# Causal and distance attention with a routed top-2 mixture of feed-forward experts

A Trainium2 kernel in raw Bass, and a series of changes to it. Each change is traced through the code, then its result is given.

The kernel applies causal multi-head attention, distance-based attention and a top-2 mixture of feed-forward experts to two batches of 2048 rows that stay in `pr.x`. In `mixture`, 128 steps (2 batches, 4 chunks, 2 experts, 8 column tiles) run through the tensor engine's `up`, a Gelu on the scalar engine, a gated split into `hh` and `hl` on the vector engine, and the tensor engine's `down`, which trails `up` by `LAG` steps. Column turns, routing sums, logits, spread gates and turned biases all share the single PSUM bank `side`. The list `before` prepares batch 0, and `beside(n)` gives extra work after step `n`; the tensor, scalar and vector engines walk the same lists, and each performs the kinds for which it has a branch. Inside the block, only semaphore counts order the engines against each other.

## The inputs

The reference program's inputs, by name, type and shape:

~~~text
L0_attn_a_x: float32 [2, 2048, 256]
L0_attn_b_Wq: float32 [256, 256]
L0_attn_b_bq: float32 [256]
L0_attn_b_Wk: float32 [256, 256]
L0_attn_b_bk: float32 [256]
L0_attn_b_Wv: float32 [256, 256]
L0_attn_b_bv: float32 [256]
L0_attn_b_Wo: float32 [256, 256]
L0_attn_b_bo: float32 [256]
L0_ffn_Wr: float32 [256, 8]
L0_ffn_W1: float32 [8, 256, 1024]
L0_ffn_b1: float32 [8, 1024]
L0_ffn_W2: float32 [8, 1024, 256]
L0_ffn_b2: float32 [8, 256]
~~~

## The kernel

This version passes the check below. Parts that the changes do not touch are left out, as marked.

~~~python
from contextlib import ExitStack
import numpy as np
import concourse.bass as bass
from concourse import mybir
F32 = mybir.dt.float32
F32R = mybir.dt.float32r
F16 = mybir.dt.float16
U32 = mybir.dt.uint32
I32 = mybir.dt.int32
ALU = mybir.AluOpType
ACT = mybir.ActivationFunctionType
AX = mybir.AxisListType
P = 128
EPS = 1e-5
NB, S, D = 2, 2048, 256
TILES = S // P
CHUNK = 512
CHUNKS = S // CHUNK
TPC = CHUNK // P
KD = D // P
HEADS, HD = 16, 16
PAIRS = HEADS // 2
GROUPS = HEADS // 4
E, F = 8, 1024
FT = F // P
TOPK = 2
class Program:
    def __init__(self, nc, ctx, args):
        self.nc, self.stage_sems = nc, []
        self.s_out = nc.alloc_semaphore(name="out_stored")
# ... lines 31 to 45 left out
    def sb(self, ctx):
        return lambda name, shape, dt: ctx.enter_context(self.nc.sbuf_tensor(name, shape, dt))
    def ps(self, ctx):
        return lambda name, shape, dt: ctx.enter_context(self.nc.psum_tensor(name, shape, dt))
    def sems(self, stage, *names):
        made = [self.nc.alloc_semaphore(name=f"{stage}_{n}") for n in names]
        self.stage_sems += made
        return made
    def end_stage(self):
        self.nc.clear_and_free_semaphores(self.stage_sems)
        self.nc.all_engine_barrier()
        self.stage_sems = []
class Norm:
    CHAIN = 11
    def __init__(self, pr, st, b):
        self.pr, self.b = pr, b
        self.s_stats, self.s_aggr, self.s_chain = pr.sems(st, f"stats{b}", f"aggr{b}", f"newton{b}")
    def stats(self, dve, t):
        dve.bn_stats(self.pr.stats[:, t, :], self.pr.x[:, self.b * TILES + t, :]).then_inc(self.s_stats, 1)
    def rest(self, dve):
        pr, b = self.pr, self.b
        for t in range(TILES):
            dve.wait_ge(self.s_stats, t + 1)
            dve.bn_aggr(pr.mv[:, b, t, :], pr.stats[:, t, :]).then_inc(self.s_aggr, 1)
        dve.wait_ge(self.s_aggr, TILES)
        v, y, a, c = pr.vare[:], pr.rstd[:, b, :], pr.newton[:, 0, :], pr.newton[:, 1, :]
        dve.tensor_scalar(v, pr.mv[:, b, :, 1], EPS, None, ALU.add).then_inc(self.s_chain, 1)
        dve.wait_ge(self.s_chain, 1)
        dve.tensor_scalar(y.bitcast(I32), v.bitcast(I32), -0.5, float(0x5F3759DF), ALU.mult, ALU.add)\
           .then_inc(self.s_chain, 1)
        for i in range(3):
            dve.wait_ge(self.s_chain, 3 * i + 2)
            dve.scalar_tensor_tensor(out=a, in0=v, scalar=-0.5, in1=y, op0=ALU.mult, op1=ALU.mult).then_inc(self.s_chain, 1)
            dve.wait_ge(self.s_chain, 3 * i + 3)
            dve.tensor_tensor(c, a, y, ALU.mult).then_inc(self.s_chain, 1)
            dve.wait_ge(self.s_chain, 3 * i + 4)
            dve.scalar_tensor_tensor(out=y, in0=c, scalar=1.5, in1=y, op0=ALU.add, op1=ALU.mult).then_inc(self.s_chain, 1)
        dve.wait_ge(self.s_chain, self.CHAIN)
    def whole(self, dve):
        for t in range(TILES):
            self.stats(dve, t)
        self.rest(dve)
def setup(pr):
    nc = pr.nc
    s_x, s_w, s_zero, s_made, s_turned = pr.sems("setup", "x", "w", "zero", "made", "turned")
    with ExitStack() as ctx:
# ... lines 92 to 95 left out
        def _(pe):
            pe.wait_ge(s_w, 5 * 16)
            pe.wait_ge(s_made, 3)
            pe.transpose(bias_cols[:], bias_rows[:], pr.ident[0:4 * KD, 0:4 * KD]).then_inc(s_turned, 1)
        @block.vector
        def _(dve):
            dve.wait_ge(s_turned, 1)
            dve.tensor_copy(pr.bias_b[:].rearrange("p i k -> p (i k)"), bias_cols[:])
        @block.sync
        def _(sp):
            for i in range(8):
                n = NB * TILES // 8
                sp.dma_start(pr.x[:, n * i:n * i + n, :], pr.x_d.rearrange("b (t p) d -> p (b t) d", p=P)[:, n * i:n * i + n, :])\
                    .then_inc(s_x, 16)
            sp.wait_ge(s_x, 8 * 16)
            sp.wait_ge(s_w, 5 * 16)
        @block.scalar
        def _(act):
            act.dma_start(pr.wr[:], pr.Wr.rearrange("(k p) e -> p k e", p=P)).then_inc(s_w, 16)
            for i, v in enumerate((pr.bq, pr.bk, pr.bv, pr.bo)):
                act.dma_start(bias_rows[KD * i:KD * i + KD, :], v.rearrange("(k p) -> k p", p=P)).then_inc(s_w, 16)
        @block.gpsimd
        def _(pool):
            pool.memset(pr.ident[:], 0.0).then_inc(s_zero, 1)
            pool.memset(pr.ident16[:], 0.0).then_inc(s_zero, 1)
            pool.memset(pr.ones[:], 1.0).then_inc(s_made, 1)
            pool.wait_ge(s_zero, 2)
            for m in (pr.ident, pr.ident16):
                pool.affine_select(out=m[:], in_=m[:], compare_op=ALU.not_equal, fill=1.0, base=0,
                                   pattern=[[-1, P]], channel_multiplier=1).then_inc(s_made, 1)
def head_attention(pr, b):
    nc, x = pr.nc, pr.x
    st = f"a{b}"
    with ExitStack() as ctx:
# ... lines 130 to 133 left out
        ZR = 3
        split_m = sb(f"{st}_split_m", [P, ZR, HEADS, 2, 2, HD], F16)
        split_f = sb(f"{st}_split_f", [P, ZR, HEADS, 2, 2, HD], F16)
        UR = 4
# ... lines 138 to 141 left out
        SR = 3
# ... lines 143 to 162 left out
        def span(c, kt):
            skip = max(0, kt - TPC * c) * P
            return skip, CHUNK - skip
        with nc.Block() as block:
# ... lines 167 to 207 left out
            def _(act):
                for t in range(TILES + 2):
                    if t < TILES:
                        act.wait_ge(s_xn, t + 1)
                        if t >= ZR:
                            act.wait_ge(s_tmov, t - ZR + 1)
                            act.wait_ge(s_tfix, t - ZR + 1)
                        twice = values[:, t, :, 0:HD].unsqueeze(2).to_broadcast([P, HEADS, 2, HD])
                        act.activation(split_m[:, t % ZR, :, :, 0, :], twice, ACT.Copy).then_inc(s_hi, 1)
                        act.activation(split_f[:, t % ZR, :, 0, :, :], twice, ACT.Copy).then_inc(s_hi, 1)
                    if t >= 2:
                        u = t - 2
                        act.wait_ge(s_tmov, u + 1)
                        act.activation(moving[:, :, u * P:(u + 1) * P],
                                       turned[:, u % 3, :].rearrange("p (r n) -> p r n", r=PAIRS), ACT.Copy).then_inc(s_emov, 1)
                for n, (c, g, kt) in enumerate(steps):
                    skip, w = span(c, kt)
                    for a in range(2):
                        u = 2 * n + a
                        act.wait_ge(s_scores, u + 1)
                        if u >= UR:
                            act.wait_ge(s_pv, (u - UR) // 2 + 1)
                        act.activation(probs[:, u % UR, :, 0:w], scores[:, 2 * (u % SR):2 * (u % SR) + 2, 0:w], ACT.Exp,
                                       scale=HD ** -0.5).then_inc(s_exp, 1)
            @block.gpsimd
            def _(pool):
                pool.memset(values[:, :, :, HD:32], 1.0).then_inc(s_zero, 1)
                for t in range(TILES):
                    pool.wait_ge(s_hi, 2 * t + 2)
                    twice = values[:, t, :, 0:HD].unsqueeze(2).to_broadcast([P, HEADS, 2, HD])
                    pool.tensor_tensor(split_f[:, t % ZR, :, 1, :, :], twice, split_f[:, t % ZR, :, 0, :, :],
                                       ALU.subtract).then_inc(s_lo_f, 1)
                for u in masked:
                    pool.wait_ge(s_exp, u + 1)
                    tri = probs[:, u % UR, :, 0:P]
                    pool.affine_select(out=tri, in_=tri, compare_op=ALU.is_ge, fill=0.0, base=0,
                                       pattern=[[0, 2], [1, P]], channel_multiplier=-1).then_inc(s_mask, 1)
            @block.tensor
            def _(pe):
                for t in range(TILES):
# ... lines 248 to 253 left out
                    for split, bank, turned_tile in ((split_m, t % 3, s_tmov), (split_f, 3 + t % 3, s_tfix)):
                        for r in range(PAIRS):
                            mm = pe.transpose(turned[:, bank, r * P:(r + 1) * P],
                                              split[:, t % ZR, 2 * r:2 * r + 2].rearrange("p a i j e -> p (a i j e)"),
                                              pr.ident16[:])
# ... lines 259 to 264 left out
                def products(n):
                    c, g, kt = steps[n]
                    i = c * GROUPS + g
                    skip, w = span(c, kt)
                    if kt == 0 and i >= 2:
                        pe.wait_ge(s_added, i - 1)
                    pe.wait_ge(s_exp, 2 * n + 2)
# ... lines 272 to 281 left out
                turned_groups = 0
                for n, (c, g, kt) in enumerate(steps):
                    skip, w = span(c, kt)
                    q0 = c * CHUNK + skip
# ... lines 286 to 294 left out
                    if n >= 1:
                        products(n - 1)
                    if turned_groups < len(group_end) and n == group_end[turned_groups] + 2:
                        turn_out(turned_groups)
                        turned_groups += 1
                products(len(steps) - 1)
                for i in range(turned_groups, len(group_end)):
                    turn_out(i)
class NormedColumns:
    RING = 4
    def __init__(self, pr, st, sb, banks):
        self.pr, self.banks = pr, banks
        self.xn = sb(f"{st}_xn", [P, self.RING, D], F32)
        self.hi = sb(f"{st}_xhi", [P, KD, S], F32R)
        self.lo = sb(f"{st}_xlo", [P, KD, S], F32R)
        self.s_xn, self.s_turn, self.s_hi, self.s_lo = pr.sems(st, "xn", "turn", "xhi", "xlo")
    def bank(self, use):
        return self.banks[use % len(self.banks)].rearrange("p (k n) -> p k n", k=KD)
    def norm(self, dve, use, b, pair):
        if use >= self.RING // 2:
            dve.wait_ge(self.s_turn, use - self.RING // 2 + 1)
        for i in range(2):
            t = 2 * pair + i
            dve.tensor_scalar(self.xn[:, (2 * use + i) % self.RING, :], self.pr.x[:, b * TILES + t, :],
                              self.pr.mv[:, b, t, 0:1], self.pr.rstd[:, b, t:t + 1], ALU.subtract, ALU.mult)\
               .then_inc(self.s_xn, 1)
    def turn(self, pe, use):
        n = len(self.banks)
        if use >= n:
            pe.wait_ge(self.s_lo, use - n + 1)
        pe.wait_ge(self.s_xn, 2 * use + 2)
        for i in range(2):
            for k in range(KD):
                mm = pe.transpose(self.bank(use)[:, k, i * P:(i + 1) * P],
                                  self.xn[:, (2 * use + i) % self.RING, k * P:(k + 1) * P], self.pr.ident[:])
        mm.then_inc(self.s_turn, 1)
    def high(self, act, use, pair):
        act.wait_ge(self.s_turn, use + 1)
        act.activation(self.hi[:, :, 2 * P * pair:2 * P * (pair + 1)], self.bank(use), ACT.Copy).then_inc(self.s_hi, 1)
    def low(self, dve, use, pair):
        dve.wait_ge(self.s_hi, use + 1)
        cols = slice(2 * P * pair, 2 * P * (pair + 1))
        dve.tensor_tensor(self.lo[:, :, cols], self.bank(use), self.hi[:, :, cols].bitcast(F32), ALU.subtract)\
           .then_inc(self.s_lo, 1)
def split_product(pe, out, fixed_hi, fixed_lo, moving_hi, moving_lo, first, last):
    pe.matmul(out, fixed_hi, moving_hi, start=first, stop=False)
    pe.matmul(out, fixed_hi, moving_lo, start=False, stop=False)
    return pe.matmul(out, fixed_lo, moving_hi, start=False, stop=last)
# ... lines 343 to 354 left out
    def vector(dve, c, half):
        n = c * (TPC // 2) + half
        dve.wait_ge(s_turned, n + 1)
        xv = pr.x[:, b * TILES + c * TPC + 2 * half:b * TILES + c * TPC + 2 * half + 2, :]
        dve.tensor_tensor(xv, xv, turn_bank[:].rearrange("p (t d) -> p t d", t=2), ALU.add).then_inc(s_added, 1)
    return tensor, vector, s_turned, s_added
def mixture(pr, layer):
    nc = pr.nc
    st = f"f{layer}"
    with ExitStack() as ctx:
        sb, ps = pr.sb(ctx), pr.ps(ctx)
        raw1 = sb(f"{st}_raw1", [P, TOPK, KD, F], F32)
        raw2 = sb(f"{st}_raw2", [P, TOPK, FT, D], F32)
        w1h = sb(f"{st}_w1h", [P, TOPK, KD, F], F32R)
        w1l = sb(f"{st}_w1l", [P, TOPK, KD, F], F32R)
        w2h = sb(f"{st}_w2h", [P, TOPK, FT, D], F32R)
        w2l = sb(f"{st}_w2l", [P, TOPK, FT, D], F32R)
        HR, LAG = 4, 3
        gel = sb(f"{st}_gelu", [P, HR, CHUNK], F32)
        hh = sb(f"{st}_hh", [P, HR, CHUNK], F32R)
        hl = sb(f"{st}_hl", [P, HR, CHUNK], F32R)
        ysb = sb(f"{st}_y", [P, KD, CHUNK], F32)
        xp = sb(f"{st}_xp", [P, 4, D], F32)
        BR = TOPK * (FT + KD)
        brow = sb(f"{st}_brow", [BR, P], F32)
        bcol = sb(f"{st}_bcol", [P, NB, BR], F32)
        b2w = sb(f"{st}_b2w", [P, NB, 2, KD], F32)
        pooled = sb(f"{st}_pooled", [P, KD], F32)
        logits = sb(f"{st}_logits", [1, E], F32)
        best = sb(f"{st}_best", [1, 8], F32)
        best_i = sb(f"{st}_best_i", [1, NB, 8], U32)
        gate = sb(f"{st}_gate", [1, 8], F32)
        gates = sb(f"{st}_gates", [P, NB, TOPK], F32)
        hps = ps(f"{st}_h", [P, 2, CHUNK], F32)
        yps = ps(f"{st}_ypsum", [P, 2 * KD, CHUNK], F32)
        misc = ps(f"{st}_misc", [P, CHUNK], F32)
        side = ps(f"{st}_side", [P, CHUNK], F32)
        cols = NormedColumns(pr, st, sb, [side[:]])
        norms = {b: Norm(pr, st, b) for b in range(NB)}
        (s_xp, s_sum, s_pooled, s_logit, s_logits, s_best, s_besti, s_diff, s_tanh, s_gate, s_spread, s_gates,
         s_b2w, s_bturn, s_bcol) = pr.sems(
            st, "xp", "sum", "pooled", "logit", "logits", "best", "besti", "diff", "tanh", "gate", "spread", "gates",
            "b2w", "bturn", "bcol")
        s_braw, s_wh, s_wl, s_h, s_gelu, s_hh, s_hl, s_used, s_y = pr.sems(
            st, "braw", "wh", "wl", "h", "gelu", "hh", "hl", "used", "y")
        s_raw = pr.sems(st, "raw1_0", "raw2_0", "raw1_1", "raw2_1")
        add_tensor, add_vector, s_rturned, s_added = add_columns(pr, st, misc)
        CS = TOPK * FT
        BS = CHUNKS * CS
        steps = [(q, c, e, j) for q in range(NB) for c in range(CHUNKS) for e in range(TOPK) for j in range(FT)]
        WP = 16
        def part(i):
            e, w, k = i // 8, (i % 8) // 4, i % 4
            if w == 0:
                views = [m[:, e, :, 256 * k:256 * k + 256] for m in (raw1, w1h, w1l)]
            else:
                views = [m[:, e, 2 * k:2 * k + 2, :] for m in (raw2, w2h, w2l)]
            return s_raw[2 * e + w], views
        sums = (29, 30, 31, 32, 33, 34)
        def beside(n):
            q, at = divmod(n, BS)
            work = []
            c, a = divmod(at, CS)
            last_batch = q == NB - 1
            if not (last_batch and c == CHUNKS - 1):
                first = {7: 0, 10: 1}
                pair = lambda i: (q, 2 * (c + 1) + i) if c < CHUNKS - 1 else (q + 1, i)
                for f, i in first.items():
                    if f <= a <= f + 2:
                        work.append((("norm", "turn", "low")[a - f], pair(i)))
            if not last_batch:
                if at < 16:
                    work.append(("stats", (1, at)))
                if at == 16:
                    work.append(("norms", 1))
                if at in sums:
                    work += [("xp", (q + 1, t)) for t in range(3 * sums.index(at), min(3 * sums.index(at) + 3, TILES))]
                if at - 1 in sums:
                    work += [("sum", (q + 1, t)) for t in range(3 * sums.index(at - 1), min(3 * sums.index(at - 1) + 3, TILES))]
                work += [(kind, q + 1) for kind, when in
                         (("pool", 37), ("logits", 38), ("route", 39), ("gate", 44), ("spread", 45), ("gates", 46),
                          ("turn_biases", 47), ("biases", 48)) if at == when]
                if 56 <= at:
                    work.append(("weights", (q + 1, at - 56)))
            else:
                if at < 16:
                    work.append(("stats", (0, at)))
                if at == 16:
                    work.append(("norms", 0))
            if at < 8:
                work.append(("weights", (q, 8 + at)))
            return work
        before = []
        for t in range(TILES):
            before += [("xp", (0, t)), ("sum", (0, t))]
        before += [("pool", 0), ("logits", 0), ("route", 0), ("norm", (0, 0)), ("norm", (0, 1)), ("turn", (0, 0)),
                   ("low", (0, 0)), ("turn", (0, 1)), ("low", (0, 1)), ("gate", 0), ("spread", 0), ("gates", 0),
                   ("turn_biases", 0), ("biases", 0)]
        before += [("weights", (0, i)) for i in range(8)]
        with nc.Block() as block:
            @block.sync
            def _(sp):
                for q in range(NB):
                    sp.wait_ge(s_besti, q + 1)
                    for e in range(TOPK):
                        n = sp.value_load(best_i[0:1, q, e:e + 1], min_val=0, max_val=E - 1)
                        if q >= 1:
                            sp.wait_ge(s_wl, WP * (q - 1) + 8 * e + 4)
                        sp.dma_start(raw1[:, e], pr.W1[bass.ds(n, 1)].rearrange("o (k p) f -> p (o k) f", p=P)).then_inc(s_raw[2 * e], 16)
                        if q >= 1:
                            sp.wait_ge(s_bturn, q)
                        sp.dma_start(brow[FT * e:FT * e + FT, :], pr.b1[bass.ds(n, 1)].rearrange("o (j p) -> (o j) p", p=P)).then_inc(s_braw, 16)
                        o = TOPK * FT + KD * e
                        sp.dma_start(brow[o:o + KD, :], pr.b2[bass.ds(n, 1)].rearrange("o (k p) -> (o k) p", p=P)).then_inc(s_braw, 16)
                        if q >= 1:
                            sp.wait_ge(s_wl, WP * (q - 1) + 8 * e + 8)
                        sp.dma_start(raw2[:, e], pr.W2[bass.ds(n, 1)].rearrange("o (j p) d -> p (o j) d", p=P)).then_inc(s_raw[2 * e + 1], 16)
            @block.tensor
            def _(pe):
                use = [0]
                routed, turned = [0], [0]
                def do(kind, what):
                    if kind == "turn":
                        pe.wait_ge(s_logits, routed[0])
                        if turned[0]:
                            pe.wait_ge(s_bcol, turned[0])
                        cols.turn(pe, use[0])
                        use[0] += 1
                    elif kind == "sum":
                        q, t = what
                        pe.wait_ge(s_xp, TILES * q + t + 1)
                        if t == 0 and q >= 1:
                            pe.wait_ge(cols.s_lo, use[0])
                        for k in range(KD):
                            mm = pe.matmul(side[:, k:k + 1], xp[:, t % 4, k * P:(k + 1) * P], pr.ones[:, 0:1],
                                           start=(t == 0 and k == 0), stop=(t == TILES - 1), skip_group_check=True)
                        mm.then_inc(s_sum, 1)
                    elif kind == "logits":
                        pe.wait_ge(s_pooled, what + 1)
                        for k in range(KD):
                            mm = pe.matmul(side[0:1, 0:E], pooled[:, k:k + 1], pr.wr[:, k, :], start=(k == 0), stop=(k == KD - 1))
                        mm.then_inc(s_logit, 1)
                        routed[0] += 1
                    elif kind == "spread":
                        pe.wait_ge(s_gate, what + 1)
                        pe.wait_ge(cols.s_lo, use[0])
                        pe.wait_ge(s_logits, what + 1)
                        pe.matmul(side[:, 0:TOPK], pr.ones[0:1, :], gate[0:1, 4:4 + TOPK], start=True, stop=True).then_inc(s_spread, 1)
                    elif kind == "turn_biases":
                        pe.wait_ge(s_braw, 4 * 16 * (what + 1))
                        pe.wait_ge(s_gates, what + 1)
                        pe.transpose(side[:, 0:BR], brow[:], pr.ident[0:BR, 0:BR]).then_inc(s_bturn, 1)
                        turned[0] += 1
                def up(n):
                    q, c, e, j = steps[n]
                    if c == 0:
                        pe.wait_ge(s_wl, WP * q + 8 * e + j // 2 + 1)
                    if e == 0 and j == 0:
                        pe.wait_ge(cols.s_lo, (TILES // 2) * q + 2 * (c + 1))
                    if n >= 2:
                        pe.wait_ge(s_gelu, n - 1)
                    for k in range(KD):
                        mm = split_product(pe, hps[:, n % 2, :], w1h[:, e, k, j * P:(j + 1) * P], w1l[:, e, k, j * P:(j + 1) * P],
                                           cols.hi[:, k, c * CHUNK:(c + 1) * CHUNK], cols.lo[:, k, c * CHUNK:(c + 1) * CHUNK],
                                           k == 0, k == KD - 1)
                    mm.then_inc(s_h, 1)
                def down(n):
                    q, c, e, j = steps[n]
                    chunk = CHUNKS * q + c
                    if c == 0:
                        pe.wait_ge(s_wl, WP * q + 8 * e + 4 + j // 2 + 1)
                    if e == 0 and j == 0 and chunk >= 2:
                        pe.wait_ge(s_y, KD * (chunk - 1))
                    pe.wait_ge(s_hl, n + 1)
                    for k in range(KD):
                        mm = split_product(pe, yps[:, KD * (chunk % 2) + k, :], w2h[:, e, j, k * P:(k + 1) * P],
                                           w2l[:, e, j, k * P:(k + 1) * P], hh[:, n % HR, :], hl[:, n % HR, :],
                                           e == 0 and j == 0, e == TOPK - 1 and j == FT - 1)
                    mm.then_inc(s_used, 1)
                for work in before:
                    do(*work)
                for n in range(len(steps) + LAG):
                    if n < len(steps):
                        up(n)
                    if n >= LAG:
                        down(n - LAG)
                    chunk, at = divmod(n, CS)
                    if 1 <= chunk < NB * CHUNKS and at in (4, 6):
                        add_tensor(pe, chunk - 1, (at - 4) // 2, ysb, s_y)
                    if n < len(steps):
                        for work in beside(n):
                            do(*work)
                for half in range(2):
                    add_tensor(pe, NB * CHUNKS - 1, half, ysb, s_y)
            @block.scalar
            def _(act):
                use = [0]
                def do(kind, what):
                    if kind == "turn":
                        cols.high(act, use[0], what[1])
                        use[0] += 1
                    elif kind == "route":
                        act.wait_ge(s_diff, what + 1)
                        act.activation(gate[0:1, 2:3], gate[0:1, 0:1], ACT.Tanh, scale=0.5).then_inc(s_tanh, 1)
                        act.activation(gate[0:1, 3:4], gate[0:1, 0:1], ACT.Tanh, scale=-0.5).then_inc(s_tanh, 1)
                    elif kind == "weights":
                        q, i = what
                        arrived, (raw, hi, lo) = part(i)
                        act.wait_ge(arrived, 16 * (q + 1))
                        if q >= 1:
                            last = (q - 1) * BS + (CHUNKS - 1) * CS + FT * (i // 8 + 1)
                            act.wait_ge(s_h if i % 8 < 4 else s_used, last)
                        act.activation(hi, raw, ACT.Copy).then_inc(s_wh, 1)
                for work in before:
                    do(*work)
                for n, (q, c, e, j) in enumerate(steps):
                    if c == 0 and e == 0 and j == 0:
                        act.wait_ge(s_bcol, q + 1)
                    act.wait_ge(s_h, n + 1)
                    if n >= HR:
                        act.wait_ge(s_hl, n - HR + 1)
                    act.activation(gel[:, n % HR, :], hps[:, n % 2, :], ACT.Gelu, bias=bcol[:, q, FT * e + j:FT * e + j + 1])\
                       .then_inc(s_gelu, 1)
                    for work in beside(n):
                        do(*work)
            @block.vector
            def _(dve):
                normed, lows = [0], [0]
                def do(kind, what):
                    if kind == "norm":
                        q, pair = what
                        cols.norm(dve, normed[0], q, pair)
                        normed[0] += 1
                    elif kind == "low":
                        q, pair = what
                        cols.low(dve, lows[0], pair)
                        lows[0] += 1
                    elif kind == "stats":
                        norms[what[0]].stats(dve, what[1])
                    elif kind == "norms":
                        norms[what].rest(dve)
                    elif kind == "xp":
                        q, t = what
                        n = TILES * q + t
                        if n >= 4:
                            dve.wait_ge(s_sum, n - 3)
                        dve.tensor_scalar(xp[:, t % 4, :], pr.x[:, q * TILES + t, :], pr.mv[:, q, t, 0:1],
                                          pr.rstd[:, q, t:t + 1], ALU.subtract, ALU.mult).then_inc(s_xp, 1)
                    elif kind == "pool":
                        q = what
                        dve.wait_ge(s_sum, TILES * (q + 1))
                        dve.tensor_scalar(pooled[:], side[:, 0:KD], 1.0 / S, None, ALU.mult).then_inc(s_pooled, 1)
                    elif kind == "route":
                        q = what
                        dve.wait_ge(s_logit, q + 1)
                        dve.tensor_copy(logits[:], side[0:1, 0:E]).then_inc(s_logits, 1)
                        dve.wait_ge(s_logits, q + 1)
                        dve.max(best[:], logits[:]).then_inc(s_best, 1)
                        dve.wait_ge(s_best, q + 1)
                        dve.max_index(best_i[:, q, :], best[:], logits[:]).then_inc(s_besti, 1)
                        dve.tensor_tensor(gate[0:1, 0:1], best[0:1, 0:1], best[0:1, 1:2], ALU.subtract).then_inc(s_diff, 1)
                    elif kind == "gate":
                        q = what
                        dve.wait_ge(s_tanh, 2 * (q + 1))
                        dve.tensor_scalar(gate[0:1, 4:6], gate[0:1, 2:4], 0.5, 0.5, ALU.mult, ALU.add).then_inc(s_gate, 1)
                    elif kind == "gates":
                        q = what
                        dve.wait_ge(s_spread, q + 1)
                        dve.tensor_copy(gates[:, q, :], side[:, 0:TOPK]).then_inc(s_gates, 1)
                    elif kind == "biases":
                        q = what
                        dve.wait_ge(s_bturn, q + 1)
                        dve.tensor_copy(bcol[:, q, :], side[:, 0:BR]).then_inc(s_bcol, 1)
                        dve.wait_ge(s_bcol, q + 1)
                        dve.wait_ge(s_gates, q + 1)
                        o = TOPK * FT
                        dve.tensor_scalar(b2w[:, q, 0, :], bcol[:, q, o:o + KD], gates[:, q, 0:1], None, ALU.mult).then_inc(s_b2w, 1)
                        dve.wait_ge(s_b2w, 2 * q + 1)
                        dve.scalar_tensor_tensor(out=b2w[:, q, 1, :], in0=bcol[:, q, o + KD:o + 2 * KD], scalar=gates[:, q, 1:2],
                                                 in1=b2w[:, q, 0, :], op0=ALU.mult, op1=ALU.add).then_inc(s_b2w, 1)
                    elif kind == "weights":
                        q, i = what
                        arrived, (raw, hi, lo) = part(i)
                        dve.wait_ge(s_wh, WP * q + i + 1)
                        dve.tensor_tensor(lo, raw, hi.bitcast(F32), ALU.subtract).then_inc(s_wl, 1)
                def result(chunk):
                    q = chunk // CHUNKS
                    dve.wait_ge(s_used, (chunk + 1) * CS)
                    dve.wait_ge(s_b2w, 2 * (q + 1))
                    if chunk >= 1:
                        dve.wait_ge(s_rturned, (TPC // 2) * chunk)
                    for k in range(KD):
                        dve.tensor_scalar(ysb[:, k, :], yps[:, KD * (chunk % 2) + k, :], b2w[:, q, 1, k:k + 1], None, ALU.add)\
                           .then_inc(s_y, 1)
                for work in before:
                    do(*work)
                for n, (q, c, e, j) in enumerate(steps):
                    dve.wait_ge(s_gelu, n + 1)
                    if n >= HR:
                        dve.wait_ge(s_used, n - HR + 1)
                    dve.tensor_scalar(hh[:, n % HR, :], gel[:, n % HR, :], gates[:, q, e:e + 1], None, ALU.mult).then_inc(s_hh, 1)
                    dve.wait_ge(s_hh, n + 1)
                    dve.scalar_tensor_tensor(out=hl[:, n % HR, :], in0=gel[:, n % HR, :], scalar=gates[:, q, e:e + 1],
                                             in1=hh[:, n % HR, :].bitcast(F32), op0=ALU.mult, op1=ALU.subtract).then_inc(s_hl, 1)
                    chunk, at = divmod(n, CS)
                    if chunk >= 1 and at == 3:
                        result(chunk - 1)
                    if chunk >= 1 and at in (5, 6):
                        add_vector(dve, chunk - 1, at - 5)
                    for work in beside(n):
                        do(*work)
                result(NB * CHUNKS - 1)
                for half in range(2):
                    add_vector(dve, NB * CHUNKS - 1, half)
class DistanceWeights:
    def __init__(self, pr, ctx):
        nc = pr.nc
        sb = pr.sb(ctx)
        self.hi, self.lo = {}, {}
        for name in ("q", "k", "vo"):
            self.hi[name] = sb(f"w{name}_hi", [P, KD, D], F32R)
# ... lines 676 to 678 left out
        with ExitStack() as tmp:
            tsb, ps = pr.sb(tmp), pr.ps(tmp)
            raw = {n: tsb(f"w{n}_raw", [P, KD, D], F32) for n in ("q", "k", "v", "o", "vo")}
            vcol = tsb("wv_turned", [P, KD, D], F32)
            turn = ps("dw_turn", [P, KD, D], F32)
            prod = ps("dw_prod", [P, KD, D], F32)
            bias = ps("dw_bias", [P, KD], F32)
            block = tmp.enter_context(nc.Block())
            @block.sync
            def _(sp):
                for n, w in (("v", pr.Wv), ("o", pr.Wo), ("q", pr.Wq), ("k", pr.Wk)):
                    sp.dma_start(raw[n][:], w.rearrange("(k p) n -> p k n", p=P)).then_inc(s_w, 16)
            @block.tensor
            def _(pe):
                pe.wait_ge(s_w, 64)
                for r in range(KD):
                    for k in range(KD):
                        mm = pe.transpose(turn[:, k, r * P:(r + 1) * P], raw["v"][:, r, k * P:(k + 1) * P], pr.ident[:])
                mm.then_inc(s_vturn, 1)
                pe.wait_ge(s_vcol, 1)
                for r in range(KD):
                    for k in range(KD):
                        mm = pe.matmul(prod[:, r, :], vcol[:, k, r * P:(r + 1) * P], raw["o"][:, k, :],
                                       start=(k == 0), stop=(k == KD - 1))
                mm.then_inc(s_vo, 1)
                for m in range(KD):
                    for k in range(KD):
                        mm = pe.matmul(bias[:, m:m + 1], raw["o"][:, k, m * P:(m + 1) * P], pr.bias_b[:, 2, k:k + 1],
                                       start=(k == 0), stop=(k == KD - 1))
                mm.then_inc(s_bvo, 1)
            @block.vector
            def _(dve):
                dve.wait_ge(s_vturn, 1)
                dve.tensor_copy(vcol[:], turn[:]).then_inc(s_vcol, 1)
                dve.wait_ge(s_vo, 1)
                dve.tensor_copy(raw["vo"][:], prod[:]).then_inc(s_vo32, 1)
                dve.wait_ge(s_vo32, 1)
                dve.wait_ge(s_w, 64)
                for n in ("q", "k", "vo"):
                    dve.tensor_copy(self.hi[n][:], raw[n][:]).then_inc(s_hi, 1)
                for i, n in enumerate(("q", "k", "vo")):
                    dve.wait_ge(s_hi, i + 1)
                    dve.tensor_tensor(self.lo[n][:], raw[n][:], self.hi[n][:].bitcast(F32), ALU.subtract).then_inc(s_lo, 1)
                dve.wait_ge(s_bvo, 1)
                dve.tensor_tensor(pr.bvo[:], bias[:], pr.bias_b[:, 3, :], ALU.add).then_inc(s_bias, 1)
def distance_weights(pr, ctx):
    return DistanceWeights(pr, ctx)
def distance_attention(pr, b, w):
    nc = pr.nc
    st = f"b{b}"
    with ExitStack() as ctx:
# ... lines 730 to 739 left out
        with ExitStack() as part:
# ... lines 741 to 744 left out
            s_v, s_vhi, s_vlo, s_p, s_p32, s_phi, s_plo, s_sq, s_len, s_lenc = pr.sems(
                st, "v", "vhi", "vlo", "p", "p32", "phi", "plo", "sq", "len", "lenc")
            tasks = [(n, c) for n in "kq" for c in range(CHUNKS)]
            with nc.Block() as block:
                @block.tensor
                def _(pe):
                    for u in range(TILES // 2):
                        cols.turn(pe, u)
                    for u in range(TILES // 2):
                        pe.wait_ge(cols.s_lo, min(u + TILES // 2 - 2, TILES // 2))
                        if u >= 3:
                            pe.wait_ge(s_vlo, u - 2)
# ... lines 757 to 791 left out
                def _(act):
                    for u in range(TILES // 2):
                        cols.high(act, u, u)
                    for u in range(TILES // 2):
                        act.wait_ge(s_v, u + 1)
                        act.activation(vhi[:, 2 * u:2 * u + 2, :], banks[:, (u + 2) % 3, :].rearrange("p (t d) -> p t d", t=2),
                                       ACT.Copy).then_inc(s_vhi, 1)
                    for i, (n, c) in enumerate(tasks):
                        for m in range(KD):
                            j = KD * i + m
                            act.wait_ge(s_p, j + 1)
                            if i >= 2:
                                act.wait_ge(s_sq, j - 3)
                                act.wait_ge(s_plo, j - 3)
                            act.activation(qk32[:, i % 2, m, :], outs[:, j % 4, :], ACT.Identity,
                                           bias=pr.bias_b[:, 0 if n == "q" else 1, m:m + 1]).then_inc(s_p32, 1)
                @block.gpsimd
                def _(pool):
                    for i in range(len(tasks)):
                        for m in range(KD):
                            pool.wait_ge(s_p32, KD * i + m + 1)
                            if i >= 2:
                                pool.wait_ge(s_len, i - 1)
                            t32 = qk32[:, i % 2, m, :]
                            pool.tensor_tensor(square[:, i % 2, m, :], t32, t32, ALU.mult).then_inc(s_sq, 1)
                @block.vector
                def _(dve):
# ... lines 819 to 846 left out
        with ExitStack() as part:
            psb = pr.sb(part)
            R = 4
# ... lines 850 to 862 left out
            def summed(n):
                return (TILES - 1) * (n // TILES) + max(n % TILES, 1)
            with nc.Block() as block:
                @block.tensor
                def _(pe):
# ... lines 868 to 892 left out
                    LAG = 3
# ... lines 894 to 907 left out
                def _(act):
                    def second(n):
                        act.wait_ge(s_score, n + 1)
                        if n >= R:
                            act.wait_ge(s_plo, n - R + 1)
                            act.wait_ge(s_acc, summed(n - R))
                        act.activation(p32[:, n % R, :], score[:, n % R, :], ACT.Exp).then_inc(s_p32, 1)
                    for n, (c, kt) in enumerate(steps):
                        act.wait_ge(s_dist, n + 1)
                        if n >= R:
                            act.wait_ge(s_p32, n - R + 1)
                        act.activation(score[:, n % R, :], dist[:, n % R, :], ACT.Exp, scale=-1.0,
                                       bias=nksq[:, kt:kt + 1]).then_inc(s_score, 1)
                        if n >= 1:
                            second(n - 1)
                    second(len(steps) - 1)
                @block.gpsimd
                def _(pool):
                    done = 0
                    for n, (c, kt) in enumerate(steps):
                        if kt == 0:
                            continue
                        pool.wait_ge(s_p32, n + 1)
                        acc = psum_acc[:, c % 2, :]
                        if kt == 1:
                            if c >= 2:
                                pool.wait_ge(s_den, c - 1)
                            pool.tensor_tensor(acc, p32[:, (n - 1) % R, :], p32[:, n % R, :], ALU.add).then_inc(s_acc, 1)
                        else:
                            pool.wait_ge(s_acc, done)
                            pool.tensor_tensor(acc, acc, p32[:, n % R, :], ALU.add).then_inc(s_acc, 1)
                        done += 1
                @block.vector
# ... lines 941 to 949 left out
                    def result(c):
                        dve.wait_ge(s_den, c + 1)
                        dve.reciprocal(rden[:], misc[:]).then_inc(s_rden, 1)
                        dve.wait_ge(s_rden, c + 1)
                        dve.wait_ge(s_pv, TILES * (c + 1))
                        if c >= 1:
                            dve.wait_ge(s_rturned, (TPC // 2) * c)
                        for m in range(KD):
                            dve.tensor_tensor(ysb[:, m, :], outs[:, KD * (c % 2) + m, :], rden[:], ALU.mult).then_inc(s_on, 1)
                        for m in range(KD):
                            dve.wait_ge(s_on, KD * c + m + 1)
                            dve.tensor_scalar(ysb[:, m, :], ysb[:, m, :], pr.bvo[:, m:m + 1], None, ALU.add).then_inc(s_y, 1)
# ... lines 962 to 984 left out
def finish(pr):
    s_out = pr.s_out
    with pr.nc.Block() as block:
        @block.sync
        def _(sp):
            for b in range(NB):
                sp.dma_start(pr.out_d[b].rearrange("(t p) d -> p t d", p=P), pr.x[:, b * TILES:(b + 1) * TILES, :]).then_inc(s_out, 16)
            sp.wait_ge(s_out, 32)
# ... lines 993 to 1009 left out
_INS = ["L0_attn_a_x", "L0_attn_b_Wq", "L0_attn_b_bq", "L0_attn_b_Wk", "L0_attn_b_bk", "L0_attn_b_Wv",
        "L0_attn_b_bv", "L0_attn_b_Wo", "L0_attn_b_bo", "L0_ffn_Wr", "L0_ffn_W1", "L0_ffn_b1", "L0_ffn_W2", "L0_ffn_b2"]
def kernel(**inputs):
# ... lines 1013 to 1016 left out
    for name in _INS:
        a = np.ascontiguousarray(inputs[name])
        arrays[f"in_{name}"] = a
        args.append(nc.dram_tensor(f"in_{name}", a.shape, mybir.dt.from_np(a.dtype), kind="ExternalInput").ap())
    args.append(nc.dram_tensor("out_0", (NB, S, D), F32, kind="ExternalOutput").ap())
# ... lines 1022 to 1025 left out
~~~

## The check

Each version is built for the chip and then run in the instruction-level simulator with its race detector on. The run must end, and the outputs must be finite and agree with the reference within bounds. A version can fail by a data race (a PSUM bank conflict among them), a semaphore race, a deadlock, NaN or inf, wrong values, a read of memory that it has not written, or a refusal by the build. The simulator fills memory that was never written with NaN and refuses most reads of bytes that still belong to an earlier tile.

## Change 1, to the kernel above

~~~diff
--- before.py
+++ after.py
@@ -432,8 +432,8 @@
                 if at - 1 in sums:
                     work += [("sum", (q + 1, t)) for t in range(3 * sums.index(at - 1), min(3 * sums.index(at - 1) + 3, TILES))]
                 work += [(kind, q + 1) for kind, when in
-                         (("pool", 37), ("logits", 38), ("route", 39), ("gate", 44), ("spread", 45), ("gates", 46),
-                          ("turn_biases", 47), ("biases", 48)) if at == when]
+                         (("pool", 37), ("logits", 38), ("route", 39), ("gate", 41), ("spread", 42), ("gates", 43),
+                          ("turn_biases", 45), ("biases", 46)) if at == when]
                 if 56 <= at:
                     work.append(("weights", (q + 1, at - 56)))
             else:
~~~

The change moves the second batch's "gate", "spread", "gates", "turn_biases" and "biases" two or three steps earlier in `beside`. Two things are to be checked: whether "gates" has copied the spread gates out of `side` before the turn at step 43 writes that bank, and whether `cols.high` and `cols.low` have finished reading `side` before "turn_biases" at step 45 overwrites it.

At step 42 "spread" writes `side[:, 0:TOPK]`. At step 43 the tensor engine issues `up(43)`, `down(40)` and the turn with `use` 7, which waits for `s_logits` 2, `s_bcol` 1, `s_lo` 7 and `s_xn` 16. The vector engine raises the last two at steps 41 and 42, and `down(40)` needs only `s_hl` 41. The "gates" copy comes on the vector engine at step 43, after `s_spread` 2, and on the tensor engine its `s_gates` is awaited only by "turn_biases". Nothing holds the turn for the copy: its four transposes may write all 512 columns of `side` before or during that read. The Trainium skill's page "PSUM — Partial Sum Buffer" calls such an overlap a collision.

`cols.high` reads `side` after the Gelu of step 43, and `cols.low` raises `s_lo` to 8 at step 44. At step 45 "turn_biases" waits for `s_braw` 128 and `s_gates` 2, while `up(45)` and `down(42)` wait for `s_gelu` 44 and `s_hl` 43. None of these depends on that turn's `cols.high` or `cols.low`, so this pair is unordered too. It lies two steps later, so the conflict at step 43 is met first.

Verdict: it fails with a data race.

Result: the version failed with a data race.

~~~text
PsumBankConflict: PSUM bank conflict (core 0): DVE READ(f0_side) and the earlier PE WRITE(f0_side) both use PSUM bank 7, partitions 0-31, and nothing orders them: the earlier instruction is PE instruction #3830 and engine DVE is only synchronized with PE instructions through #3820. Two engines may not access one 2048-byte PSUM bank within the same 32-partition quadrant at the same time, reads included and whether or not their bytes overlap (here partitions 0-127 on PE and 0-127 on DVE): the bank is one single-ported RAM per partition and the hardware does not arbitrate. On trn2 the NEFF runs to completion and NRT reports TRAINIUM_NC_ERROR_TYPE_PSUM_COLLISION (NRT_EXEC_COMPLETED_WITH_ERR, code 1004), a colliding read can return corrupted data and a colliding Activation or DVE write is mostly dropped; measured for every pairing of a PE write, an Activation read or write and a DVE read or write in one block, clean across quadrants and across banks. Order the two with a semaphore wait, or put them on different banks. (neuron-cc's scheduler fences such pairs, in a pass concourse does not run; Tile serializes the accesses to each PSUM bank.)
[cut]
~~~

## Change 2, to the kernel above

~~~diff
--- before.py
+++ after.py
@@ -617,8 +617,6 @@
                         q = what
                         dve.wait_ge(s_tanh, 2 * (q + 1))
                         dve.tensor_scalar(gate[0:1, 4:6], gate[0:1, 2:4], 0.5, 0.5, ALU.mult, ALU.add).then_inc(s_gate, 1)
-                    elif kind == "gates":
-                        q = what
                         dve.wait_ge(s_spread, q + 1)
                         dve.tensor_copy(gates[:, q, :], side[:, 0:TOPK]).then_inc(s_gates, 1)
                     elif kind == "biases":
@@ -657,10 +655,10 @@
                     dve.scalar_tensor_tensor(out=hl[:, n % HR, :], in0=gel[:, n % HR, :], scalar=gates[:, q, e:e + 1],
                                              in1=hh[:, n % HR, :].bitcast(F32), op0=ALU.mult, op1=ALU.subtract).then_inc(s_hl, 1)
                     chunk, at = divmod(n, CS)
-                    if chunk >= 1 and at == 3:
+                    if chunk >= 1 and at == 2:
                         result(chunk - 1)
-                    if chunk >= 1 and at in (5, 6):
-                        add_vector(dve, chunk - 1, at - 5)
+                    if chunk >= 1 and at in (4, 6):
+                        add_vector(dve, chunk - 1, (at - 4) // 2)
                     for work in beside(n):
                         do(*work)
                 result(NB * CHUNKS - 1)
~~~

The change folds the vector engine's "gates" work into "gate", and moves `result` to step 2 and `add_vector` to steps 4 and 6 of a chunk. Two things are to be checked: whether the tensor engine can reach "spread" at step 45 while the vector engine waits on `s_spread` at step 44, and whether `s_used` can reach `result`'s threshold with the vector engine stopped at step 2.

For step 44, `beside` lists "low" before "gate". The vector engine therefore raises `s_lo` to 8 and `s_gate` to 2 before it stops at `dve.wait_ge(s_spread, q + 1)`. On the way to "spread" the tensor engine needs `s_hl` 42 and 43 for `down(41)` and `down(42)`, and `s_gelu` 44 for `up(45)`; all come from steps up to 43. "spread" itself waits for `s_gate` 2, `s_lo` 8 and `s_logits` 2, all raised. It issues and frees the copy. In `before` the order "low", "gate" gives the same with `s_lo` 2 and `s_gate` 1. "turn_biases" still waits for `s_gates` before it overwrites `side`.

At step 16c+2, `result` waits for `s_used` 16c, which `down(16c-1)` raises in tensor iteration 16c+2. That iteration needs `s_gelu` 16c+1 and `s_hl` 16c, both from earlier steps. For c = 4, `up` asks for at most `s_wl` 18, and 24 are raised by step 63. `add_vector` at steps 4 and 6 follows `result` and pairs with the `add_tensor` calls at the same two steps.

Verdict: it passes the check.

Result: the version passed the check.

## Change 3, to the kernel above

~~~diff
--- before.py
+++ after.py
@@ -504,7 +504,6 @@
                         pe.wait_ge(s_braw, 4 * 16 * (what + 1))
                         pe.wait_ge(s_gates, what + 1)
                         pe.transpose(side[:, 0:BR], brow[:], pr.ident[0:BR, 0:BR]).then_inc(s_bturn, 1)
-                        turned[0] += 1
                 def up(n):
                     q, c, e, j = steps[n]
                     if c == 0:
@@ -533,11 +532,11 @@
                     mm.then_inc(s_used, 1)
                 for work in before:
                     do(*work)
-                for n in range(len(steps) + LAG):
+                for n in range(len(steps) + 2):
                     if n < len(steps):
                         up(n)
-                    if n >= LAG:
-                        down(n - LAG)
+                    if n >= 2:
+                        down(n - 2)
                     chunk, at = divmod(n, CS)
                     if 1 <= chunk < NB * CHUNKS and at in (4, 6):
                         add_tensor(pe, chunk - 1, (at - 4) // 2, ysb, s_y)
~~~

The change deletes `turned[0] += 1`, which disables the turn's wait on `s_bcol`, and makes `down` trail `up` by two steps instead of `LAG`. Two things are to be checked: whether the copy of `side` into `bcol` is finished before the next `cols.turn` writes `side`, and whether the `s_hl` and `s_wl` values that the earlier `down` awaits can be reached without work queued behind it.

"biases" copies `side` into `bcol` and then executes `dve.wait_ge(s_bcol, q + 1)`, so later vector instructions start only after the copy has completed. The next turn after batch 0's biases is at step 8, with `use` 2, and waits for `s_xn` 6, raised by the "norm" at step 7. Batch 1's "biases" run at step 48; the next turn, at step 56 with `use` 8, waits for `s_xn` 18 from the "norm" at step 55. Both counts lie behind the copy, so `s_xn` orders it before the transposes.

In iteration n, `down(n - 2)` waits for `s_hl` n-1. The vector step n-2 needs `s_gelu` n-1, which follows `up(n-2)`, and `s_used` n-5, raised by `down(n-6)` in iteration n-4; both are earlier on the tensor engine. For e = 1 in batch 0, `down(8)` asks for `s_wl` 13 and `down(14)` for 16, supplied at vector steps 4 and 7. Batch 1 shifts these by 64 steps. `result` at step 16c+3 needs `s_used` 16c, raised in iteration 16c+1. The range of 130 still issues all 128 `down` calls.

Verdict: it passes the check.

Result: the version passed the check.
